# A change to a kernel

A Trainium2 kernel in raw Bass. Each change is traced through the code before it is run; then its result is given, and at the end why.

## The inputs

The reference program's inputs, by name, type and shape:

~~~text
x: float32 [4, 256, 256]
fside_BxSxS_0: float32 [4, 256, 256]
cond_512: float32 [4, 64]
L0_cond_w: float32 [256]
L0_cond_u: float32 [256]
L0_attn_W: float32 [256, 256]
L0_attn_g1: float32 [16]
L0_attn_g2: float32 [16]
L0_attn_g3: float32 [16]
L0_cond2_w: float32 [256]
L0_cond2_u: float32 [256]
L0_ffn_weight: bfloat16 [256, 256]
L0_ffn_bias: bfloat16 [256]
L1_cond_w: float32 [256]
L1_cond_u: float32 [256]
L1_attn_w_q: float32 [256, 256]
L1_attn_w_k: float32 [256, 256]
L1_attn_w_v: float32 [256, 256]
L1_attn_w_o: float32 [256, 256]
L1_cond2_w: float32 [256]
L1_cond2_u: float32 [256]
L1_ffn_w1: float32 [1024, 256]
L1_ffn_w2: float32 [256, 1024]
~~~

## The kernel

This version passes the check below. Parts that the changes do not touch are left out, as marked.

~~~python
from contextlib import ExitStack
import numpy as np
import concourse.bass as bass
from concourse import mybir
ALU = mybir.AluOpType
ACT = mybir.ActivationFunctionType
AX = mybir.AxisListType.X
F32 = mybir.dt.float32
BF16 = mybir.dt.bfloat16
F16 = mybir.dt.float16
UP = 1024.0
FP8 = mybir.dt.float8e4
P = 128
B, T, C = 4, 256, 256
HALF = C // P
TT = T // P
SEG = HALF * T
N = B * SEG
H, D = 16, 16
SLOT = 32
CH = 4
PAIRS = H // 2
# ... lines 23 to 27 left out
EPS_Q8 = 1e-6
# ... lines 29 to 33 left out
STEPS = [
    "cond_sum", "cond_tanh", "decay_exp", "ek_raw", "ekv_done", "decay_ready", "decay_edge", "prep_done",
    "pool_chain", "dve_chain", "act_chain", "pads_set",
    "m_done", "mv_done", "scan_done", "den_early", "num_early", "mid_added0", "mid_added1", "mid_added2", "back_added0", "back_added1",
    "back_added2", "ln_done", "rec_done", "gate_ready",
    "tanh_done", "a_done", "x_done",
    "proj0_done", "sq0_done", "ss0_done", "rs0_done", "k0_done", "v0_done", "ktr0_done", "kT0_done", "qT0_done",
# ... lines 41 to 47 stand in the diff
    "xqtr_done", "xqT_done", "hid_done", "relu_done", "rowscale_done", "sqr_done", "hq_done", "hqtr_done",
    "hqT_done", "ffn1_done", "res_done", "stored0", "stored1",
]
def build(nc, xT_d, kT_d, vec_d, cond_d, gains_d, gcol_d, attn0_d, ffn0_d, bias0_d, attn1_d, w1_d, w2_d,
          ident_d, rope_d, out_d):
    ctx = ExitStack()
    with ctx:
        def sb(name, shape, dt=F32):
            return ctx.enter_context(nc.sbuf_tensor(name, shape, dt))
        S = {n: ctx.enter_context(nc.semaphore(n)) for n in LOADS + STEPS}
        xT = sb("xT", [P, N])
        kT = sb("kT", [P, N])
        sg = sb("sg", [P, N])
# ... lines 61 to 63 left out
        G = [sb(f"G{l}", [P, N]) for l in range(LAYERS)]
# ... lines 65 to 79 left out
        ident = sb("ident", [P, P])
        identb = sb("identb", [P, P], BF16)
# ... lines 82 to 92 left out
        w8 = sb("w8", [P, HALF, C], BF16)
        w8q = sb("w8q", [P, HALF, C], FP8)
        bias8 = sb("bias8", [P, HALF], BF16)
        rope = sb("rope", [P, TT, 2, D])
        kp = sb("kp", [P, 2, 2 * TT * H, SLOT])
# ... lines 98 to 108 left out
        rs = sb("rs", [P, TT * H])
        pm = cond[:, 2, 0:B]
        sc8 = cond[:, 2, 8:16]
# ... lines 112 to 123 left out
        rot1 = [G[1][:, i * SEG:(i + 1) * SEG].rearrange("p (h d) -> p h d", d=D) for i in range(2)]
        rot2 = [G[1][:, (2 + i) * SEG:(3 + i) * SEG].rearrange("p (h d) -> p h d", d=D) for i in range(2)]
# ... lines 126 to 143 left out
        PM = ctx.enter_context(nc.psum_tensor("PM", [P, 2, 512], F32))
        PO = ctx.enter_context(nc.psum_tensor("PO", [P, 2, 512], F32))
        def seg(b, lo=0, n=SEG):
            return slice(b * SEG + lo, b * SEG + lo + n)
        def wkv_at(n):
# ... lines 149 to 155 stand in the diff
            return [n for at, n in WKV1.items() if at + lag == p]
        def exps(slots):
            return (slots + 1) // 2 + slots // 2 * 2 * TT
        def added(n):
            return 16 * len([m for m in range(EARLY, n + 1) if m % RING == n % RING])
        def vt_col(buf, row):
            return vt[:, buf, row, :]
# ... lines 163 to 174 stand in the diff
        @block.sync
        def _(sp):
            for b in range(B):
                sp.dma_start(kT[:, seg(b)], kT_d[:, seg(b)]).then_inc(S[f"ld_k{b}"], 16)
# ... lines 179 to 181 left out
            for b in range(B):
                sp.dma_start(xT[:, seg(b)], xT_d[:, seg(b)]).then_inc(S[f"ld_x{b}"], 16)
            sp.dma_start(w0[:], attn0_d).then_inc(S["ld_attn0"], 16)
            sp.dma_start(ident[:], ident_d).then_inc(S["ld_ident"], 16)
            sp.dma_start(gains[:], gains_d.partition_broadcast(P)).then_inc(S["ld_gains"], 16)
            sp.dma_start(gcol[:], gcol_d).then_inc(S["ld_gcol"], 16)
            sp.dma_start(w8[:], ffn0_d).then_inc(S["ld_ffn0"], 16)
            sp.dma_start(bias8[:], bias0_d).then_inc(S["ld_ffn0"], 16)
            sp.dma_start(rope[:], rope_d).then_inc(S["ld_rope"], 16)
            sp.wait_ge(S["a_done"], B)
# ... lines 192 to 202 left out
        def _(pool):
            count = [0]
            def link(ins):
                count[0] += 1
                ins.then_inc(S["pool_chain"], 1)
                pool.wait_ge(S["pool_chain"], count[0])
            def wkv(n):
                l, b, r = wkv_at(n)
                pool.wait_ge(S["mv_done"], n + 1)
                pool.wait_ge(S["scan_done"], 4 * n + 2)
                nc.gpsimd.dma_start(fwd[:, r], mid[:, r], accum_op=ALU.add).then_inc(S[f"mid_added{r}"], 16)
                pool.wait_ge(S[f"mid_added{r}"], added(n))
                pool.wait_ge(S["scan_done"], 4 * n + 4)
                nc.gpsimd.dma_start(fwd[:, r], bwd[:, r], accum_op=ALU.add).then_inc(S[f"back_added{r}"], 16)
            def v_rows(b):
# ... lines 218 to 220 left out
                nc.gpsimd.tensor_tensor(vt[:, b % 2, :, 0:D], kp[:, b % 2, 0:TT * H, 0:D],
                                        gains[:, 2, None, :].broadcast_to([P, TT * H, D]),
                                        ALU.mult).then_inc(S["v0_done"], 1)
# ... lines 224 to 228 left out
            nc.gpsimd.tensor_scalar(fb[:], cth[:], 0.05, 0.45, ALU.mult, ALU.add).then_inc(S["decay_ready"], 1)
            link(nc.gpsimd.tensor_scalar(dtf[:], cth[:], 0.25, 0.75, ALU.mult, ALU.add))
            pool.wait_ge(S["decay_exp"], 2)
            for l in range(LAYERS):
                nc.gpsimd.tensor_tensor(dec[:, l], dw[:, l, None, :].broadcast_to([P, B, HALF]),
                                        dtf[:, :, None].broadcast_to([P, B, HALF]),
                                        ALU.mult).then_inc(S["decay_ready"], 1)
            nc.gpsimd.memset(kp[:, 0], 0.0).then_inc(S["pads_set"], 1)
            nc.gpsimd.memset(kp[:, 1], 0.0).then_inc(S["pads_set"], 1)
# ... lines 238 to 240 left out
            for p in range(B * PAIRS):
                if p % PAIRS == 4 and p // PAIRS + 1 < B:
                    v_rows(p // PAIRS + 1)
                for n in steps0(p, 0):
                    wkv(n)
# ... lines 246 to 248 left out
            kq, kk = slice(0, TT * H), slice(TT * H, 2 * TT * H)
            pool.wait_ge(S["pv0_done"], B * CH)
            nc.gpsimd.memset(vt[:, :, :, D:2 * D], 1.0).then_inc(S["v_ones"], 1)
            link(nc.gpsimd.memset(kp[:, 0, kk, :], 0.0))
            link(nc.gpsimd.memset(kp[:, :, kk, D:D + 1], 1.0))
            link(nc.gpsimd.memset(kp[:, :, :, D + 1:D + 1 + TT], 0.0))
            for u in range(TT):
# ... lines 256 to 276 stand in the diff
            def tanh(s, b):
                if s == 0:
                    act.wait_ge(S[f"ld_x{b}"], 16)
                else:
                    act.wait_ge(S["x_done"], B * (s - 1) + b + 1)
                if s == 1:
                    act.wait_ge(S["proj0_done"], b + 1)
                if s == 2:
                    act.wait_ge(S["xq8_done"], b + 1)
                if s == 3:
                    act.wait_ge(S["vproj_done"], b + 1)
                nc.scalar.activation(sg[:, seg(b)], xT[:, seg(b)], ACT.Tanh, scale=0.5).then_inc(S["tanh_done"], 1)
            def prepare(n):
                l, b, r = wkv_at(n)
                if RING <= n < RING + EARLY:
                    act.wait_ge(S["den_early"], n - RING + 1)
                elif n >= RING + EARLY:
                    act.wait_ge(S[f"mid_added{r}"], added(n - RING))
                for h in range(HALF):
                    nc.scalar.activation(mid[:, r, 0, h * T:(h + 1) * T], kT[:, seg(b, h * T, T)], ACT.Exp,
# ... lines 297 to 301 left out
                nc.scalar.activation(DT[n % 2][:, 0:SEG].rearrange("p (h t) -> p h t", t=T)[:, :, 1:T],
                                     dec[:, l, b, :, None].broadcast_to([P, HALF, T - 1]),
                                     ACT.Copy).then_inc(S["prep_done"], 1)
            def wkv(n):
                l, b, r = wkv_at(n)
                if n < EARLY:
                    act.wait_ge(S["den_early"], n + 1)
                else:
                    act.wait_ge(S[f"back_added{r}"], added(n))
                nc.scalar.activation(fwd[:, r, 0], fwd[:, r, 0], ACT.Ln, bias=lnmin[:]).then_inc(S["ln_done"], 1)
                act.wait_ge(S["ln_done"], n + 1)
                nc.scalar.activation(fwd[:, r, 0], fwd[:, r, 0], ACT.Exp, scale=-1.0).then_inc(S["rec_done"], 1)
            for b in range(B):
                act.wait_ge(S[f"ld_k{b}"], 16)
                nc.scalar.activation(ek[:, seg(b)], kT[:, seg(b)], ACT.Exp).then_inc(S["ek_raw"], 1)
# ... lines 317 to 332 left out
            def rms(b):
# ... lines 334 to 337 left out
                nc.scalar.activation(sq, PM[:, 0, :], ACT.Square).then_inc(S["sq0_done"], 1)
# ... lines 339 to 345 left out
            def kT_copy(b):
                act.wait_ge(S["ktr0_done"], b + 1)
                if b >= 2:
                    act.wait_ge(S["qk0_done"], PAIRS * (b - 1))
                rows = PM[:].rearrange("p k (c t) -> p (k c) t", t=T)
                nc.scalar.activation(khigh[b % 2], rows, ACT.Copy).then_inc(S["kT0_done"], 1)
                nc.scalar.activation(qhigh[b % 2], rows, ACT.Copy, scale=gq[:]).then_inc(S["kT0_done"], 1)
            def yT_copy(b, turned, used, done):
# ... lines 354 to 356 left out
                nc.scalar.activation(yT[:], PM[:, 1, :].rearrange("p (h t) -> p h t", h=HALF),
                                     ACT.Copy).then_inc(S[done], 1)
            def rows_copy(q, ready, used, done):
# ... lines 360 to 362 left out
                nc.scalar.activation(yc[:, q % 2], PO[:, q % 2, 0:T], ACT.Copy).then_inc(S[done], 1)
            rms(0)
            wkv(1)
            act.wait_ge(S["gains_done"], 1)
            kT_copy(0)
            for p in range(SLOTS0):
                b, j = divmod(p, PAIRS)
                for n in steps0(p, 6):
                    wkv(n)
                for n in steps0(p, -1):
                    prepare(n)
                if p < B * PAIRS:
# ... lines 375 to 390 left out
                    rows_copy(p // 2 - 2, "pv0_done", "turned0_done", "rows0_done")
                if j == 2 and b + 1 < B:
                    rms(b + 1)
                if j == 5 and b + 1 < B:
# ... lines 395 to 407 stand in the diff
                act.wait_ge(S["wscale_done"], 1)
                w = (w1f, w2f)[n]
                nc.scalar.activation(w, w, ACT.Copy, scale=wsc[:, 4 + n:5 + n],
                                     bias=ROUND).then_inc(S["wround_done"], 1)
            def hqT_copy(t):
# ... lines 413 to 415 left out
                nc.scalar.activation(hqT[t % 2], PO[:, 0, :].bitcast(BF16), ACT.Copy,
# ... lines 417 to 422 left out
            def x3_copy(b):
                act.wait_ge(S["tok_done"], b + 1)
                nc.scalar.activation(x3tok[b], PM[:, 1, :].rearrange("p (u c) -> p u c", u=TT),
                                     ACT.Copy).then_inc(S["x3_done"], 1)
            for p in SLOTS1:
                b, j = p // PAIRS, p % PAIRS
                for t in ffn1_tiles(p, 4):
                    hqT_copy(t)
                for n in steps1(p, 6):
                    wkv(n)
# ... lines 433 to 435 left out
                if j == 0 and 2 <= b <= B + 1:
                    tanh(3, b - 2)
# ... lines 438 to 441 left out
                if 0 <= p < B * PAIRS:
                    if p >= 4:
                        act.wait_ge(S["pv1_done"], (p - 4) // 2 + 1)
                    for i in range(2):
                        act.wait_ge(S["s1_done"], 2 * p + i + 1)
                        nc.scalar.activation(E[:, p % 4, i, 0:384], PS[:, i, 0:384], ACT.Exp,
# ... lines 448 to 455 stand in the diff
                    if bb >= 3:
                        act.wait_ge(S["pv1_done"], CH * (bb - 2))
                    nc.scalar.activation(vt[:, bb % 3, :, 0:D], PM[:, 0, :].rearrange("p (h d) -> p h d", d=D),
# ... lines 459 to 473 stand in the diff
                    if bb >= 2:
                        act.wait_ge(S["mx_mm_done"], PAIRS * (bb - 1))
                    nc.scalar.activation(kTb[bb % 2], PM[:].rearrange("p k (c t) -> p (k c) t", t=T),
                                         ACT.Copy).then_inc(S["kTb_done"], 1)
                    nc.scalar.activation(kT1[bb % 3][:], PM[:].rearrange("p k (c t) -> p (k c) t", t=T),
                                         ACT.Copy).then_inc(S["kT1_done"], 1)
                if j == 5 and 0 <= b + 1 < B:
                    bb = b + 1
                    act.wait_ge(S["qre_done"], bb + 1)
                    if bb >= 2:
                        act.wait_ge(S["s1_done"], 2 * PAIRS * (bb - 1))
                    nc.scalar.activation(qT1[bb % 2][:, :, :], PM[:].rearrange("p k (c t) -> p (k c) t", t=T),
# ... lines 486 to 489 left out
        def _(dve):
            count = [0]
            def link(ins):
                count[0] += 1
                ins.then_inc(S["dve_chain"], 1)
                dve.wait_ge(S["dve_chain"], count[0])
            def gate(n):
                l, b, r = wkv_at(n)
                dve.wait_ge(S["rec_done"], n + 1)
                if n < EARLY:
                    dve.wait_ge(S["num_early"], n + 1)
                nc.vector.scalar_tensor_tensor(G[l][:, seg(b)], fwd[:, r, 0], 1e8, fwd[:, r, 1], ALU.min,
                                               ALU.mult).then_inc(S["gate_ready"], 1)
            def inputs(n):
                l, b, r = wkv_at(n)
                if l == 0:
                    dve.wait_ge(S["ek_raw"], b + 1)
                    dve.wait_ge(S["decay_ready"], 1)
                    link(nc.vector.tensor_scalar(vf[:, seg(b)], kT[:, seg(b)], fb[:, b:b + 1], None, ALU.mult))
                    link(nc.vector.tensor_scalar(ek[:, seg(b)], ek[:, seg(b)], EXP30, None, ALU.min))
                    nc.vector.tensor_tensor(ekv[:, seg(b)], ek[:, seg(b)], vf[:, seg(b)],
                                            ALU.mult).then_inc(S["ekv_done"], 1)
                dve.wait_ge(S["prep_done"], 3 * (n + 1))
                nc.vector.scalar_tensor_tensor(mid[:, r, 0], mid[:, r, 0], EXP30, ek[:, seg(b)], ALU.min,
                                               ALU.subtract).then_inc(S["m_done"], 1)
                dve.wait_ge(S["m_done"], n + 1)
                nc.vector.tensor_tensor(mid[:, r, 1], mid[:, r, 0], vf[:, seg(b)], ALU.mult).then_inc(S["mv_done"], 1)
                if n >= RING:
                    dve.wait_ge(S["gate_ready"], n + 1 - RING)
                dve.wait_ge(S["ekv_done"], b + 1)
            def ahead(n, i):
                l, b, r = wkv_at(n)
                src = (ek, ekv)[i]
                nc.vector.tensor_tensor_scan(fwd[:, r, i], DT[n % 2][:, 0:SEG], src[:, seg(b)], 0.0, ALU.mult,
                                             ALU.add).then_inc(S["scan_done"], 1)
            def behind(n, i):
                l, b, r = wkv_at(n)
                src = (ek, ekv)[i]
                nc.vector.tensor_tensor_scan(bwd[:, r, i][:, ::-1], DT[n % 2][:, 1:SEG + 1][:, ::-1],
                                             src[:, seg(b)][:, ::-1], 0.0, ALU.mult,
                                             ALU.add).then_inc(S["scan_done"], 1)
            def summed(n, i, done):
# ... lines 532 to 535 left out
                nc.vector.tensor_tensor(fwd[:, r, i], fwd[:, r, i], mid[:, r, i], ALU.add).then_inc(S[done], 1)
            def wkv(steps, p):
                for n in steps(p, 0):
                    inputs(n)
                for n in steps(p, 1):
                    for i in range(2):
                        ahead(n, i)
                for n in steps(p, 2):
                    for i in range(2):
                        behind(n, i)
            def gated(s, b):
                dve.wait_ge(S["tanh_done"], B * s + b + 1)
                dve.wait_ge(S["gate_ready"], B * s + b + 1)
                nc.vector.scalar_tensor_tensor(sg[:, seg(b)], sg[:, seg(b)], 1.0, G[s][:, seg(b)], ALU.add,
                                               ALU.mult).then_inc(S["a_done"], 1)
            def normed(b):
                dve.wait_ge(S["sq0_done"], b + 1)
                nc.vector.tensor_reduce(ss[:], sq.rearrange("p (h d) -> p h d", d=D), AX, ALU.add).then_inc(S["ss0_done"], 1)
# ... lines 554 to 564 left out
            def low_parts(b):
                dve.wait_ge(S["kT0_done"], 2 * b + 2)
                rows = PM[:].rearrange("p k (c t) -> p (k c) t", t=T)
                nc.vector.scalar_tensor_tensor(khl[b % 2], khigh[b % 2], gcol[:, 2:3], rows, ALU.mult,
                                               ALU.add).then_inc(S["qT0_done"], 1)
                nc.vector.scalar_tensor_tensor(qlow[b % 2], rows, gq[:], qhigh[b % 2], ALU.mult,
                                               ALU.subtract).then_inc(S["qT0_done"], 1)
            def residual(done, n, s, b):
                dve.wait_ge(S[done], n)
                nc.vector.tensor_tensor(xT[:, seg(b)], PM[:, 1, :], xT[:, seg(b)], ALU.add).then_inc(S["x_done"], 1)
            dve.wait_ge(S["ld_cond"], 16)
            nc.vector.tensor_reduce(csum[:], cond[:], AX, ALU.add).then_inc(S["cond_sum"], 1)
# ... lines 577 to 593 left out
            link(nc.vector.reciprocal(gq[:], gmax[:]))
            link(nc.vector.tensor_scalar(gq[:], gq[:], gcol[:, 0:1], gcol[:, 1:2], ALU.mult, ALU.mult))
            nc.vector.tensor_scalar(gains[:, 2], gains[:, 2], 1 / UP, None, ALU.mult).then_inc(S["gains_done"], 1)
            inputs(1)
            ahead(1, 0)
# ... lines 599 to 601 left out
            ahead(1, 1)
# ... lines 603 to 606 left out
            def sums(p):
                q = p // 2
                dve.wait_ge(S["e0_done"], exps(p + 1))
                ins = nc.vector.tensor_reduce(rsum[:, q % 2, 0:2, :],
                                              E[:, p % 4].rearrange("p i (v t) -> p i v t", v=TT), AX, ALU.add)
                ins.then_inc(S["sums_done"], 1)
            def v_over_sums(q):
# ... lines 614 to 616 left out
                link(nc.vector.reciprocal(rrec[:, q % 4], rsum[:, q % 2]))
                if c == 0:
                    dve.wait_ge(S["v0_done"], b + 1)
                rows = vt[:, b % 2].rearrange("p (v h) e -> p v h e", v=TT)[:, :, 4 * c:4 * c + 4, :]
                nc.vector.tensor_tensor(rows[:, :, :, D:2 * D], rows[:, :, :, 0:D],
                                        rrec[:, q % 4].rearrange("p g v -> p v g")[:, :, :, None]
                                        .broadcast_to([P, TT, 4, D]), ALU.mult).then_inc(S["vcols_done"], 1)
            def group_out(q):
                b, c = divmod(q, CH)
                rows = PO[:, q % 2, T:2 * T].rearrange("p (u g e) -> p u g e", u=TT, g=4)
# ... lines 627 to 629 left out
                link(nc.vector.tensor_tensor(ytmp[:], rows[:, :, :, 0:D],
                                             rrec[:, q % 4].rearrange("p g u -> p u g")[:, :, :, None]
                                             .broadcast_to([P, TT, 4, D]), ALU.mult))
                if b >= 1 and c == 0:
# ... lines 634 to 643 stand in the diff
                    v_over_sums(p // 2 - 1)
                if p % 2 == 0 and 0 <= p // 2 - 3 < B * CH:
                    group_out(p // 2 - 3)
                if j == 0 and b + 1 < B:
                    gated(0, b + 1)
# ... lines 649 to 654 left out
                wkv(steps0, p)
                if p == 2:
                    dve.wait_ge(S["ld_ffn0"], 32)
                    dve.wait_ge(S["ld_ident"], 16)
# ... lines 659 to 676 stand in the diff
            for b in range(B):
                dve.wait_ge(S["y8_done"], b + 1)
                for h in range(HALF):
# ... lines 680 to 697 stand in the diff
                if j == 0:
                    dve.wait_ge(S["qtr_done"], b + 1)
                for u, (lo, hi) in enumerate(((0, P), (P, 3 * P))):
                    at0 = max_bank(n)
                    nc.vector.tensor_reduce(kp[:, b % 2, u * H + 2 * j:u * H + 2 * j + 2, D], PS[:, at0:at0 + 2, lo:hi], AX,
                                            ALU.max, negate=True).then_inc(S["negmax_done"], 1)
            def heads_out(q):
                b, c = divmod(q, CH)
                rows = PO[:, q % 2, T:2 * T].rearrange("p (u g e) -> p u g e", u=TT, g=4)
                dve.wait_ge(S["turned1_done"], q + 1)
                link(nc.vector.reciprocal(rrec[:, q % 4].rearrange("p g u -> p u g"), rows[:, :, :, D]))
                if b >= 1 and c == 0:
                    dve.wait_ge(S["ytr1_done"], b)
                nc.vector.tensor_tensor(ytok[:, :, c * 64:(c + 1) * 64].rearrange("p u (g d) -> p u g d", g=4),
                                        rows[:, :, :, 0:D],
                                        rrec[:, q % 4].rearrange("p g u -> p u g")[:, :, :, None]
                                        .broadcast_to([P, TT, 4, D]), ALU.mult).then_inc(S["y1_done"], 1)
            def weight_abs():
                dve.wait_ge(S["ld_w1"], 16)
                link(nc.vector.tensor_reduce(wsc[:, 0:1], w1f, AX, ALU.add, apply_absolute_value=True))
                dve.wait_ge(S["ld_w2"], 16)
                nc.vector.tensor_reduce(wsc[:, 1:2], w2f, AX, ALU.add,
                                        apply_absolute_value=True).then_inc(S["wabs_done"], 1)
            def weight_scale():
                dve.wait_ge(S["wsum_done"], 1)
                link(nc.vector.tensor_scalar(wsc[:, 2:4], PM[:, 0, 0:2], 1.0 / (HID * C), EPS_BIT, ALU.mult,
                                             ALU.max))
                nc.vector.reciprocal(wsc[:, 4:6], wsc[:, 2:4]).then_inc(S["wscale_done"], 1)
            def weight_ternary(n):
                w, q = ((w1f, w1q), (w2f, w2q))[n]
                dve.wait_ge(S["wround_done"], n + 1)
                link(nc.vector.tensor_scalar(q, w, -ROUND, 1.0, ALU.add, ALU.min))
                nc.vector.tensor_scalar(q, q, -1.0, None, ALU.max).then_inc(S["wq_done"], 1)
            def quantise(b):
# ... lines 732 to 735 left out
                a = PM[:, 0, :].rearrange("p (u c) -> p u c", u=TT)
                link(nc.vector.tensor_reduce(f[:, 0], a, AX, ALU.max, apply_absolute_value=True))
# ... lines 738 to 740 left out
                for u in range(TT):
                    link(nc.vector.tensor_scalar(xrnd[b % 2][:, u], a[:, u], f[:, 3, u:u + 1], ROUND, ALU.mult,
                                                 ALU.add))
                nc.vector.tensor_scalar(xqb[b % 2], xrnd[b % 2], -ROUND, 127.0, ALU.add,
                                        ALU.min).then_inc(S["xqb_done"], 1)
                link(nc.vector.tensor_scalar(f[:, 4], f[:, 1], wsc[:, 2:3], 1.0 / 127.0, ALU.mult, ALU.mult))
                link(nc.vector.tensor_tensor(f[:, 5], f[:, 4], f[:, 4], ALU.mult))
            def xqT_copy(b):
                dve.wait_ge(S["xqtr_done"], b + 1)
                nc.vector.tensor_copy(xqT[b].rearrange("p u k t -> p (u k t)"),
                                      PM[:, 0, 0:SEG // 2].bitcast(BF16)).then_inc(S["xqT_done"], 1)
# ... lines 752 to 759 left out
            def row_scales(t):
# ... lines 761 to 763 left out
                link(nc.vector.tensor_tensor(f[:, 7], f[:, 6], f[:, 6], ALU.mult))
                link(nc.vector.tensor_scalar(f[:, 8], f[:, 7], f[:, 5], EPS_BIT, ALU.mult, ALU.max))
                link(nc.vector.reciprocal(f[:, 9], f[:, 8]))
                link(nc.vector.tensor_scalar(f[:, 10], f[:, 9], f[:, 5], 127.0, ALU.mult, ALU.mult))
                link(nc.vector.tensor_scalar(f[:, 11], f[:, 8], wsc[:, 3:4], 1.0 / 127.0, ALU.mult, ALU.mult))
            def hidden_q(t):
# ... lines 770 to 773 left out
                nc.vector.tensor_scalar(hqb[t % 2], hsq[t % 2], fs[:, b, 10, u:u + 1], 128.0, ALU.mult,
                                        ALU.add).then_inc(S["hq_done"], 1)
            def final(t):
                b, u = divmod(t, TT)
                dve.wait_ge(S["ffn1_done"], t + 1)
                dve.wait_ge(S["x3_done"], b + 1)
                if t >= 2:
# ... lines 781 to 786 stand in the diff
                    final(t)
                if j == 0 and 2 <= b <= B + 1:
                    residual("out1_done", b - 1, 2, b - 2)
                if j == 1 and 2 <= b <= B + 1:
                    gated(3, b - 2)
                if j == 3 and 2 <= b <= B + 1:
                    quantise(b - 2)
                if j == 5 and 2 <= b <= B + 1:
                    xqT_copy(b - 2)
                for t in ffn1_tiles(p, 1):
                    relu(t)
# ... lines 798 to 810 stand in the diff
                    weight_scale()
                if 0 <= p + LEAD < B * PAIRS:
                    negmax(p + LEAD)
                if p % 2 == 0 and 0 <= p // 2 - 3 < B * CH:
# ... lines 815 to 819 left out
                wkv(steps1, p)
        @block.tensor
        def _(pe):
            def project0(b):
                pe.wait_ge(S["a_done"], b + 1)
                if b == 0:
                    pe.wait_ge(S["ld_attn0"], 16)
                else:
                    pe.wait_ge(S["qT0_done"], 2 * b)
                for u in range(TT):
                    for k in range(HALF):
                        ins = nc.tensor.matmul(PM[:, 0, u * C:(u + 1) * C], sg[:, seg(b, k * T + u * P, P)],
                                               w0[:, 0, k, :], start=(k == 0), stop=(k == HALF - 1))
                ins.then_inc(S["proj0_done"], 1)
            def turn(b, first, done, wait):
                for s, n in wait:
                    pe.wait_ge(S[s], n)
                for c in range(CH):
                    for u in range(TT):
                        src = kp[:, b % 2, first + u * H + 4 * c:first + u * H + 4 * c + 4, :]
                        at = (c % 2) * T + u * P
                        ins = nc.tensor.transpose(PM[:, c // 2, at:at + P], src.rearrange("p g s -> p (g s)"), ident[:])
                ins.then_inc(S[done], 1)
            def scores0(p):
                b, j = divmod(p, PAIRS)
                c = j // 2
                if j == 0:
                    pe.wait_ge(S["qT0_done"], 2 * b + 2)
                if p >= 2:
                    pe.wait_ge(S["e0_done"], exps(p - 1))
                for u in range(TT):
                    for i in range(2):
                        r = SLOT * (2 * (j % 2) + i)
                        for n, q in enumerate((qhigh, qlow)):
# ... lines 854 to 857 left out
            def values0(q):
# ... lines 859 to 862 left out
                for v in range(TT):
                    for g in range(4):
                        ins = nc.tensor.matmul(PO[SLOT * g:SLOT * (g + 1), q % 2, 0:T], vt[:, b % 2, v * H + 4 * c + g, :],
# ... lines 866 to 868 left out
            def turn_rows(q, ready, done):
                pe.wait_ge(S[ready], q + 1)
                for u in range(TT):
                    ins = nc.tensor.transpose(PO[:, q % 2, T + u * P:T + (u + 1) * P], yc[:, q % 2, u * P:(u + 1) * P],
                                              ident[:])
                ins.then_inc(S[done], 1)
            def turn_y(b, done, wait):
                for s, n in wait:
                    pe.wait_ge(S[s], n)
                for h in range(HALF):
                    for u in range(TT):
                        ins = nc.tensor.transpose(PM[:, 1, h * T + u * P:h * T + (u + 1) * P],
                                                  ytok[:, u, h * P:(h + 1) * P], ident[:])
                ins.then_inc(S[done], 1)
            def project_out(w, ready, n, done):
                pe.wait_ge(S[ready], n)
                for o in range(HALF):
                    for k in range(HALF):
# ... lines 887 to 892 stand in the diff
            for p in range(SLOTS0):
                b, j = divmod(p, PAIRS)
                if p < B * PAIRS:
                    scores0(p)
# ... lines 897 to 901 left out
                    project0(b + 1)
                if j == 4 and b + 1 < B:
                    turn(b + 1, 0, "ktr0_done", [("k0_done", b + 2)] + ([("x_done", b - 1)] if b >= 2 else []))
                if j == 6 and 1 <= b <= B:
# ... lines 906 to 917 stand in the diff
                for o in range(HALF):
                    for k in range(HALF):
# ... lines 920 to 925 stand in the diff
                    pe.wait_ge(S["ld_attn1"], 16)
                if b == 1:
                    pe.wait_ge(S["kT1_done"], 1)
                if b >= 2:
                    pe.wait_ge(S["qT1_done"], b - 1)
                for u in range(TT):
                    for k in range(HALF):
                        ins = nc.tensor.matmul(PM[:, u, :], sg[:, seg(b, k * T + u * P, P)],
                                               w1a[:, k, 0:2, :].rearrange("p n c -> p (n c)"),
                                               start=(k == 0), stop=(k == HALF - 1))
                    ins.then_inc(S["qkproj_done"], 1)
            def project_v(b):
                pe.wait_ge(S["rope_done"], TT * b + 1)
                for u in range(TT):
                    for k in range(HALF):
                        ins = nc.tensor.matmul(PM[:, 0, u * C:(u + 1) * C], sg[:, seg(b, k * T + u * P, P)],
                                               w1a[:, k, 2, :], start=(k == 0), stop=(k == HALF - 1))
                ins.then_inc(S["vproj_done"], 1)
            ROWS = D + 1 + TT
            def maxima(n):
                b, j = divmod(n, PAIRS)
                c = j // 2
                if j == 0:
                    pe.wait_ge(S["kTb_done"], b + 1)
                    pe.wait_ge(S["qTb_done"], b + 1)
# ... lines 951 to 963 left out
            def scores1(p):
                b, j = divmod(p, PAIRS)
# ... lines 966 to 982 left out
            def values1(q):
                b, c = divmod(q, CH)
                pe.wait_ge(S["e1_done"], 4 * q + 4)
                if c == 0:
                    pe.wait_ge(S["v1_done"], b + 1)
                    pe.wait_ge(S["v_ones"], 1)
# ... lines 989 to 996 left out
            def token_rows(b):
                pe.wait_ge(S["a_done"], 3 * B + b + 1)
# ... lines 999 to 1004 left out
                for n, tile in enumerate((sg, xT)):
                    for u in range(TT):
                        for k in range(HALF):
                            at = u * C + k * P
                            ins = nc.tensor.transpose(PM[:, n, at:at + P], tile[:, seg(b, k * T + u * P, P)], ident[:])
                ins.then_inc(S["tok_done"], 1)
            def turn_x(b):
                pe.wait_ge(S["xqb_done"], b + 1)
                for u in range(TT):
                    for k in range(HALF):
                        at = (u * HALF + k) * P
# ... lines 1016 to 1018 left out
            def hidden(t):
# ... lines 1020 to 1022 left out
                if t == 0:
                    pe.wait_ge(S["e1_done"], 2 * B * PAIRS)
                if t == 1:
                    pe.wait_ge(S["negmax_done"], 2 * B * PAIRS)
# ... lines 1027 to 1034 left out
            def turn_hidden(t):
# ... lines 1036 to 1040 left out
                for k in range(HID // P):
                    ins = nc.tensor.transpose(PO[:, 0, :].bitcast(BF16)[:, k * P:(k + 1) * P],
                                              hqb[t % 2][:, k * P:(k + 1) * P], identb[:])
                ins.then_inc(S["hqtr_done"], 1)
            def down(t):
# ... lines 1046 to 1049 left out
                for k in range(HID // P):
                    ins = nc.tensor.matmul(PO[:, 1, u * C:(u + 1) * C], hqT[t % 2][:, k * P:(k + 1) * P], w2q[:, k * C:(k + 1) * C],
                                           start=(k == 0), stop=(k == HID // P - 1))
                ins.then_inc(S["ffn1_done"], 1)
            for p in SLOTS1:
                b, j = p // PAIRS, p % PAIRS
                if 0 <= p < B * PAIRS:
                    scores1(p)
                if 0 <= p + LEAD < B * PAIRS:
                    maxima(p + LEAD)
                if p == 15:
                    pe.wait_ge(S["wabs_done"], 1)
                    pe.wait_ge(S["pads_set"], 4)
                    pe.wait_ge(S["qT1_done"], B - 1)
                    nc.tensor.matmul(PM[:, 0, 0:2], ones[:], wsc[:, 0:2], start=True, stop=True)\
                        .then_inc(S["wsum_done"], 1)
                if p % 2 == 1 and 0 <= (p - 5) // 2 < B * CH:
# ... lines 1067 to 1080 stand in the diff
                    turn_x(b - 2)
                if j == 5 and 0 <= b + 1 < B:
                    turn(b + 1, 0, "qre_done", [("negmax_done", 2 * PAIRS * (b + 2)), ("kT1_done", min(b + 3, B))]
                         + ([("wscale_done", 1)] if b >= 2 else [])
# ... lines 1085 to 1142 left out
~~~

## The check

Each version is built for the chip and then run in the instruction-level simulator with its race detector on. The run must end, and the outputs must be finite and agree with the reference within bounds. A version can fail by a data race, a semaphore race, a deadlock, NaN or inf, wrong values, a read of memory that it has not written, or a refusal by the build. The simulator fills memory that was never written with NaN and refuses most reads of bytes that still belong to an earlier tile. The race detector takes semaphore waits and drains, with what follows from them, as order. Queue order serves between TensorE's matmuls and transposes, except in the row-tile case below; on another engine it does not order a compute instruction's write after an earlier compute instruction's read, whatever the distance. It also counts as data races, when nothing orders them, two engines on one PSUM bank and 32-partition quadrant, reads included; two matmuls from different row tiles of one tiling mode into one bank and quadrant; and two Pool instructions in which different Q7 cores both read or both write the same 16 partitions, the cores being counted from each operand's start partition. A wait on an engine's compute instruction covers its earlier compute instructions. Most reads of SBUF or PSUM bytes last written under another tensor's name are refused, padding included.

## Change 1, to the kernel above

~~~diff
--- before.py
+++ after.py
@@ -41,7 +41,7 @@
     "gains_done", "ln_bias","qk0_done", "e0_done", "sums_done", "pv0_done", "y0_done", "ytr0_done", "yT0_done",
     "out0_done", "vcols_done", "rows0_done", "turned0_done",
     "amax_done", "w8max_done", "w8bc_done", "w8_done", "xmax_done", "xbc_done", "xq8_done", "ffn0_done", "y8_done",
-    "qkproj_done", "vproj_done", "v_ones", "rope_done", "qkp_done", "v1_done", "qtr_done", "qTb_done", "ktr_done",
+    "qkproj_done", "vproj_done", "v_ones", "rope_done", "qkp_done", "padq_done", "v1_done", "qtr_done", "qTb_done", "ktr_done",
     "kT1_done", "kTb_done", "mx_mm_done", "negmax_done", "qre_done", "qT1_done", "s1_done", "e1_done",
     "pv1_done", "rows1_done", "turned1_done", "y1_done", "ytr1_done", "yT1_done", "out1_done",
     "wabs_done", "wsum_done", "wscale_done", "wround_done", "wq_done", "tok_done", "x3_done", "xqb_done",
@@ -149,7 +149,7 @@
             return n // B, n % B, n % RING
         EARLY = 2
         WKV0 = {4 * i: EARLY + i for i in range(PAIRS)}
-        WKV1 = {4 * i - 14: EARLY + PAIRS + i for i in range(6)}
+        WKV1 = {-18: 10, -12: 11, -6: 12, -2: 13, 2: 14, 5: 15}
         def steps0(p, lag):
             return [n for at, n in WKV0.items() if at + lag == p]
         def steps1(p, lag):
@@ -163,12 +163,18 @@
         def head_rows(c, g):
             return 4 * c + g
         SLOTS0 = B * PAIRS + 9
+        AT_QK = (-16, -12, 0, 8)
+        AT_V = (-15, -11, 1, 9)
+        AT_Q = (-14, -10, 2, 10)
+        AT_K = (-13, -9, 3, 11)
         TILES = B * TT
         FFN1_SLOT = [B * PAIRS + 2 + t + (6 if t >= TILES - TT else 0) for t in range(TILES)]
         SLOTS1 = range(-2 * PAIRS, FFN1_SLOT[-1] + 7)
         LEAD = 11
         def max_bank(n):
             return 2 if n >= LEAD or (LEAD - n) % 2 == 0 else 0
+        def due(slots, p):
+            return [i for i, at in enumerate(slots) if at == p]
         def ffn1_tiles(p, lag):
             return [t for t in range(TILES) if FFN1_SLOT[t] + lag == p]
         block = ctx.enter_context(nc.Block())
@@ -256,21 +262,16 @@
                 at = D + 1 + u
                 link(nc.gpsimd.memset(kp[half[1], :, TT * H + u * H:TT * H + (u + 1) * H, at:at + 1], BLOCKED))
                 link(nc.gpsimd.memset(kp[half[0], :, u * H:(u + 1) * H, at:at + 1], 1.0))
+            for b in range(2):
+                nc.gpsimd.memset(kp[:, b, kq, D:D + 1], 0.0).then_inc(S["padq_done"], 1)
+            wkv(10)
             for p in SLOTS1:
-                b, j = p // PAIRS + 2, p % PAIRS
                 for n in steps1(p, 0):
                     wkv(n)
-                if j == 1 and b < B:
-                    if b >= 2:
-                        pool.wait_ge(S["qre_done"], b - 1)
-                    link(nc.gpsimd.memset(kp[:, b % 2, kq, D:D + 1], 0.0))
-                    for u in range(TT):
-                        pool.wait_ge(S["rope_done"], TT * b + u + 1)
-                        for n, rows in enumerate((kq, kk)):
-                            dst = kp[:, b % 2, rows, :][:, u * H:(u + 1) * H, 0:D]
-                            nc.gpsimd.tensor_tensor(dst, rot1[u][:, n * H:(n + 1) * H, :],
-                                                    rot2[u][:, n * H:(n + 1) * H, :],
-                                                    ALU.add).then_inc(S["qkp_done"], 1)
+                if p in AT_V[2:]:
+                    b = AT_V.index(p)
+                    pool.wait_ge(S["qre_done"], b - 1)
+                    nc.gpsimd.memset(kp[:, b % 2, kq, D:D + 1], 0.0).then_inc(S["padq_done"], 1)
         @block.scalar
         def _(act):
             nc.scalar.preload_act_table_set("exp_and_others")
@@ -395,13 +396,16 @@
                     kT_copy(b + 1)
                 if j == 7 and 1 <= b <= B:
                     yT_copy(b - 1, "ytr0_done", "out0_done", "yT0_done")
-            for b in range(B):
-                tanh(1, b)
+                if p == B * PAIRS + 3:
+                    for bb in range(B - 1):
+                        tanh(1, bb)
+            tanh(1, B - 1)
             for b in range(B):
                 act.wait_ge(S["ffn0_done"], b + 1)
                 nc.scalar.activation(y8[:, b], PS[:, b, :], ACT.Copy, scale=sc8[:, 5:6]).then_inc(S["y8_done"], 1)
-            for b in range(B):
-                tanh(2, b)
+                if b >= 1:
+                    tanh(2, b - 1)
+            tanh(2, B - 1)
             prepare(min(WKV1.values()))
             nc.scalar.preload_act_table_set("natural_log_exp_and_others")
             def weight_round(n):
@@ -448,8 +452,7 @@
                                              scale=QSCALE).then_inc(S["e1_done"], 1)
                 if p % 2 == 0 and 0 <= p // 2 - 2 < B * CH:
                     rows_copy(p // 2 - 2, "pv1_done", "turned1_done", "rows1_done")
-                if j == 1 and b + 2 < B:
-                    bb = b + 2
+                for bb in due(AT_V, p):
                     if bb == 0:
                         act.wait_ge(S["pv0_done"], B * CH)
                     act.wait_ge(S["vproj_done"], bb + 1)
@@ -459,15 +462,13 @@
                                          ACT.Copy).then_inc(S["v1_done"], 1)
                 if j == 7 and 1 <= b <= B:
                     yT_copy(b - 1, "ytr1_done", "out1_done", "yT1_done")
-                if j == 2 and b + 2 < B:
-                    bb = b + 2
+                for bb in due(AT_Q, p):
                     act.wait_ge(S["qtr_done"], bb + 1)
                     if bb >= 2:
                         act.wait_ge(S["mx_mm_done"], PAIRS * (bb - 1))
                     nc.scalar.activation(qTb[bb % 2], PM[:].rearrange("p k (c t) -> p (k c) t", t=T),
                                          ACT.Copy).then_inc(S["qTb_done"], 1)
-                if j == 3 and b + 2 < B:
-                    bb = b + 2
+                for bb in due(AT_K, p):
                     act.wait_ge(S["ktr_done"], bb + 1)
                     if bb >= 3:
                         act.wait_ge(S["s1_done"], 2 * PAIRS * (bb - 2))
@@ -634,10 +635,25 @@
                     dve.wait_ge(S["ytr0_done"], b)
                 nc.vector.tensor_tensor(ytok[:, :, c * 64:(c + 1) * 64].rearrange("p u (g d) -> p u g d", g=4),
                                         rows[:, :, :, D:2 * D], ytmp[:], ALU.add).then_inc(S["y0_done"], 1)
+            def gated_max(b):
+                gated(1, b)
+                dve.wait_ge(S["a_done"], B + b + 1)
+                link(nc.vector.tensor_reduce(pm[:, b:b + 1], sg[:, seg(b)], AX, ALU.max, apply_absolute_value=True))
+            def weight8():
+                dve.wait_ge(S["w8bc_done"], 1)
+                link(nc.vector.tensor_reduce(sc8[:, 2:3], PM[:, 0, 0:P], AX, ALU.max))
+                link(nc.vector.tensor_scalar(sc8[:, 2:3], sc8[:, 2:3], EPS_Q8, None, ALU.max))
+                link(nc.vector.reciprocal(sc8[:, 6:7], sc8[:, 2:3]))
+                nc.vector.tensor_scalar(w8q[:], w8[:], sc8[:, 6:7], None, ALU.mult,
+                                        saturate=False).then_inc(S["w8_done"], 1)
             for p in range(SLOTS0):
                 b, j = divmod(p, PAIRS)
                 if j == 6 and b + 1 < B:
                     low_parts(b + 1)
+                if p == (B - 1) * PAIRS + 1:
+                    weight8()
+                if B * PAIRS + 5 <= p < 2 * B + B * PAIRS:
+                    gated_max(p - B * PAIRS - 5)
                 if 1 <= p <= B * PAIRS and (p - 1) % 2 == 0:
                     sums(p - 1)
                 if p % 2 == 0 and 0 <= p // 2 - 1 < B * CH:
@@ -659,18 +675,13 @@
                     link(nc.vector.tensor_copy(identb[:], ident[:]))
                     nc.vector.tensor_reduce(sc8[:, 0:1], w8[:].rearrange("p h c -> p (h c)"), AX, ALU.max,
                                             apply_absolute_value=True).then_inc(S["w8max_done"], 1)
-            for b in range(B):
-                gated(1, b)
-                dve.wait_ge(S["a_done"], B + b + 1)
-                link(nc.vector.tensor_reduce(pm[:, b:b + 1], sg[:, seg(b)], AX, ALU.max, apply_absolute_value=True))
+            gated_max(B - 1)
             nc.vector.tensor_reduce(sc8[:, 1:2], pm[:], AX, ALU.max).then_inc(S["xmax_done"], 1)
             dve.wait_ge(S["xbc_done"], 1)
-            link(nc.vector.tensor_reduce(sc8[:, 2:4], PM[:, 0, 0:2 * P].rearrange("p (n q) -> p n q", n=2), AX, ALU.max))
-            link(nc.vector.tensor_scalar(sc8[:, 2:4], sc8[:, 2:4], EPS_Q8, None, ALU.max))
-            link(nc.vector.tensor_tensor(sc8[:, 5:6], sc8[:, 2:3], sc8[:, 3:4], ALU.mult))
-            link(nc.vector.reciprocal(sc8[:, 6:8], sc8[:, 2:4]))
-            nc.vector.tensor_scalar(w8q[:], w8[:], sc8[:, 6:7], None, ALU.mult,
-                                    saturate=False).then_inc(S["w8_done"], 1)
+            link(nc.vector.tensor_reduce(sc8[:, 3:4], PM[:, 0, 0:P], AX, ALU.max))
+            link(nc.vector.tensor_scalar(sc8[:, 3:4], sc8[:, 3:4], EPS_Q8, None, ALU.max))
+            nc.vector.tensor_tensor(sc8[:, 5:6], sc8[:, 2:3], sc8[:, 3:4], ALU.mult)
+            link(nc.vector.reciprocal(sc8[:, 7:8], sc8[:, 3:4]))
             for b in range(B):
                 nc.vector.tensor_scalar(xq8[:, seg(b)], sg[:, seg(b)], sc8[:, 7:8], None,
                                         ALU.mult, saturate=False).then_inc(S["xq8_done"], 1)
@@ -680,18 +691,28 @@
                     link(nc.vector.tensor_scalar(y8[:, b, h * T:(h + 1) * T], y8[:, b, h * T:(h + 1) * T],
                                                  bias8[:, h:h + 1], None, ALU.add))
                 nc.vector.tensor_tensor(xT[:, seg(b)], xT[:, seg(b)], y8[:, b], ALU.add).then_inc(S["x_done"], 1)
+                if 1 <= b <= 2:
+                    gated(2, b - 1)
             def rotary(b, u):
                 ps = PM[:, u, :].rearrange("p (h d) -> p h d", d=D)
                 dve.wait_ge(S["qkproj_done"], TT * b + u + 1)
+                if b >= 2:
+                    dve.wait_ge(S["qre_done"], b - 1)
                 if b >= 1:
                     dve.wait_ge(S["qkp_done"], 2 * (TT * (b - 1) + u + 1))
                 rows, hd = 2 * H, D // 2
-                link(nc.vector.tensor_tensor(rot1[u], ps, rope[:, u, 0, None, :].broadcast_to([P, rows, D]), ALU.mult))
-                link(nc.vector.tensor_tensor(rot2[u][:, :, 0:hd], ps[:, :, hd:D],
-                                             rope[:, u, 1, None, 0:hd].broadcast_to([P, rows, hd]), ALU.mult))
+                nc.vector.tensor_tensor(rot1[u], ps, rope[:, u, 0, None, :].broadcast_to([P, rows, D]), ALU.mult)
+                nc.vector.tensor_tensor(rot2[u][:, :, 0:hd], ps[:, :, hd:D],
+                                        rope[:, u, 1, None, 0:hd].broadcast_to([P, rows, hd]), ALU.mult)
                 nc.vector.tensor_tensor(rot2[u][:, :, hd:D], ps[:, :, 0:hd],
                                         rope[:, u, 1, None, hd:D].broadcast_to([P, rows, hd]),
                                         ALU.mult).then_inc(S["rope_done"], 1)
+                dve.wait_ge(S["rope_done"], TT * b + u + 1)
+                dve.wait_ge(S["padq_done"], b + 1)
+                for n in range(2):
+                    nc.vector.tensor_tensor(kp[:, b % 2, (n * TT + u) * H:(n * TT + u + 1) * H, 0:D],
+                                            rot1[u][:, n * H:(n + 1) * H, :], rot2[u][:, n * H:(n + 1) * H, :],
+                                            ALU.add).then_inc(S["qkp_done"], 1)
             def negmax(n):
                 b, j = divmod(n, PAIRS)
                 dve.wait_ge(S["mx_mm_done"], n + 1)
@@ -781,6 +802,9 @@
                     dve.wait_ge(S[f"stored{t % 2}"], 16 * (t // 2))
                 nc.vector.scalar_tensor_tensor(otile[:, t % 2], PO[:, 1, u * C:(u + 1) * C], fs[:, b, 11, u:u + 1], x3tok[b][:, u],
                                                ALU.mult, ALU.add).then_inc(S["res_done"], 1)
+            inputs(10)
+            for i in range(2):
+                ahead(10, i)
             for p in SLOTS1:
                 b, j = p // PAIRS, p % PAIRS
                 for t in ffn1_tiles(p, 6):
@@ -798,13 +822,13 @@
                     row_scales(t)
                 for t in ffn1_tiles(p, 2):
                     hidden_q(t)
-                if j == 0 and b + 2 < B:
-                    gated(2, b + 2)
-                if j == 0 and b + 2 < B:
-                    if b == -2:
+                if p in (-3, 5):
+                    gated(2, 2 + (p + 3) // PAIRS)
+                for bb in due(AT_QK, p):
+                    if bb == 0:
                         dve.wait_ge(S["ld_rope"], 16)
                     for u in range(TT):
-                        rotary(b + 2, u)
+                        rotary(bb, u)
                 if p == 12:
                     weight_abs()
                 if p == 15:
@@ -887,6 +911,9 @@
                         ins = nc.tensor.matmul(PM[:, 1, o * T:(o + 1) * T], w[:, k, o * P:(o + 1) * P], yT[:, k, :],
                                                start=(k == 0), stop=(k == HALF - 1))
                 ins.then_inc(S[done], 1)
+            def heat(bank, n):
+                for _ in range(n):
+                    nc.tensor.matmul(bank, identb[:], identb[:, None, :].broadcast_to([P, 4, P]), start=True, stop=True)
             project0(0)
             pe.wait_ge(S["ld_ident"], 16)
             turn(0, 0, "ktr0_done", [("k0_done", 1)])
@@ -906,12 +933,16 @@
                     turn_y(b - 1, "ytr0_done", [("y0_done", CH * b), ("qT0_done", 2 * min(b + 2, B))])
                 if j == 7 and 1 <= b <= B:
                     project_out(w0[:, 1], "yT0_done", b, "out0_done")
-            pe.wait_ge(S["w8max_done"], 1)
+                if p == (B - 1) * PAIRS:
+                    pe.wait_ge(S["qT0_done"], 2 * B)
+                    pe.wait_ge(S["w8max_done"], 1)
+                    nc.tensor.matmul(PM[:, 0, 0:P], sc8[:, 0:1].broadcast_to([P, P]), ident[:],
+                                     start=True, stop=True).then_inc(S["w8bc_done"], 1)
+            heat(PO[:, 0, :], 8)
             pe.wait_ge(S["xmax_done"], 1)
-            for n in range(2):
-                ins = nc.tensor.matmul(PM[:, 0, n * P:(n + 1) * P], sc8[:, n:n + 1].broadcast_to([P, P]), ident[:],
-                                       start=True, stop=True)
-            ins.then_inc(S["xbc_done"], 1)
+            nc.tensor.matmul(PM[:, 0, 0:P], sc8[:, 1:2].broadcast_to([P, P]), ident[:],
+                             start=True, stop=True).then_inc(S["xbc_done"], 1)
+            heat(PO[:, 0, :], 3)
             pe.wait_ge(S["w8_done"], 1)
             for b in range(B):
                 pe.wait_ge(S["xq8_done"], b + 1)
@@ -920,6 +951,7 @@
                         ins = nc.tensor.matmul(PS[:, b, o * T:(o + 1) * T], w8q[:, k, o * P:(o + 1) * P],
                                                xq8[:, seg(b, k * T, T)], start=(k == 0), stop=(k == HALF - 1))
                 ins.then_inc(S["ffn0_done"], 1)
+            heat(PO[:, 0, :], 4)
             def project_qk(b):
                 pe.wait_ge(S["a_done"], 2 * B + b + 1)
                 if b == 0:
@@ -1067,14 +1099,14 @@
                     turn_rows((p - 5) // 2, "rows1_done", "turned1_done")
                 if p % 2 == 1 and 0 <= (p - 3) // 2 < B * CH:
                     values1((p - 3) // 2)
-                if j == 0 and b + 2 < B:
-                    project_qk(b + 2)
-                if j == 1 and b + 2 < B:
-                    project_v(b + 2)
-                if j == 2 and b + 2 < B:
-                    turn(b + 2, 0, "qtr_done", [("qkp_done", 2 * TT * (b + 3)), ("v1_done", b + 3)])
-                if j == 3 and b + 2 < B:
-                    turn(b + 2, TT * H, "ktr_done", [("qTb_done", b + 3)])
+                for bb in due(AT_QK, p):
+                    project_qk(bb)
+                for bb in due(AT_V, p):
+                    project_v(bb)
+                for bb in due(AT_Q, p):
+                    turn(bb, 0, "qtr_done", [("qkp_done", 2 * TT * (bb + 1)), ("padq_done", bb + 1), ("v1_done", bb + 1)])
+                for bb in due(AT_K, p):
+                    turn(bb, TT * H, "ktr_done", [("qTb_done", bb + 1)])
                 if j == 2 and 2 <= b <= B + 1:
                     token_rows(b - 2)
                 if j == 4 and 2 <= b <= B + 1:
~~~

### Trace

1. Hunks in order.
 - `STEPS`: new semaphore `padq_done`.
 - `WKV1` becomes `{-18: 10, -12: 11, -6: 12, -2: 13, 2: 14, 5: 15}`.
 - `AT_QK`, `AT_V`, `AT_Q`, `AT_K` and `due` are new slot tables.
 - Pool: rotary adds removed; two pad memsets, `wkv(10)`, and later pad memsets for b = 2, 3 (`kp`, `padq_done`).
 - ACT: `tanh(1, 0..2)` moved to slot 35; `tanh(2, b-1)` interleaved with the `y8` copies; the three copies of `vt`, `qTb`, `kTb` keyed by `due`.
 - DVE: `gated_max` at slots 37 to 39, `weight8` at slot 25 (`sc8`, `w8q`, PM bank 0); `gated(2, ...)` moved; `rotary` now adds into `kp`; `inputs(10)` and `ahead(10, i)` precede the loop.
 - PE: `heat` on PO bank 0; weight-maximum broadcast at slot 24; the projections and turns keyed by `due`.

2. Weight broadcast. PE at p=24 waits `qT0_done` 8 and `w8max_done` 1, then writes `PM[:, 0, 0:P]`. `low_parts(3)` runs at p=22 (`j == 6`, b=2) and gives the eighth increment, so the last read of PM bank 0 by `low_parts` is over. DVE reads that bank in `weight8` at p=25, after `w8bc_done`. The later write, after `xmax_done`, follows that read, because `xmax_done` comes from a later DVE instruction. Turns of y and the output projection use `PM[:, 1]`, another bank. Closed.

3. `sc8[:, 5:6]` lost its `link`. Could ACT read it early as the `y8` scale? ACT waits `ffn0_done`, PE before that waits `xq8_done`, which a later DVE instruction raises; a wait on an instruction covers the earlier ones. The next reciprocal touches only columns 3 and 7. Closed.

4. `gated_max(b)` at p = 37, 38, 39 gives b = 0, 1, 2. It waits `tanh_done` 5 to 7; ACT issues these at p = 35 after `x_done` 1 to 3 and `proj0_done`. `out0_done` for batch 2 comes at PE p = 31. The residual's slot in layer 0 is left out; nothing printed makes a loop there. `gated_max` waits `a_done` before reading `sg`. Closed as far as the printed lines go.

5. `heat(PO[:, 0, :], 8)`. Do readers of PO bank 0 remain? PE at p=38 runs `turn_y(3)` after `y0_done` 16, which covers all `group_out` reads; `turn_rows` waited `rows0_done`, covering ACT's copies. `identb` is written by DVE before `w8max_done`, which PE waited at p=24. The output has 512 fp32, one bank; the moving operand is 4 × 128 bf16. Both are within the limits the Trainium skill gives for PSUM and the tensor engine. Closed.

6. ACT and DVE around `y8`. ACT: copy 0, copy 1, `tanh(2, 0)` (needs `x_done` 5, from DVE b=0), copy 2, and so on. DVE b=1 waits `y8_done` 2, raises `x_done` 6, then `gated(2, 0)` waits `tanh_done` 9, which ACT reaches right after copy 1. At b=2, `gated(2, 1)` waits `tanh_done` 10, after copy 2. No circle.

7. First trips of the new WKV1. `prepare(10)` precedes the ACT loop, `inputs(10)` and `ahead(10, i)` precede the DVE loop, Pool calls `wkv(10)` before its loop. Lag 2 of slot -18 is -16, the first slot of `SLOTS1`, so `behind(10)` runs there. Pool `wkv(10)` waits `scan_done` 44. In DVE's p=-16, `rotary(0, u)` comes before `wkv(steps1, p)` and waits `padq_done` 1. Pool raised `padq_done` to 2 before `wkv(10)`. Closed for b=0; `rotary(1, u)` at -12 needs 2 and is met too.

8. `rotary` itself. The three multiplies have no `link`, but the adds follow `dve.wait_ge(S["rope_done"], TT * b + u + 1)`, whose instruction covers the two earlier ones. Rewriting `rot1[u]` at b=1, u=0 waits `qkp_done` 2, the adds of b=0, u=0. `kp[:, 0]` is rewritten at b=2 after `qre_done` 1, from PE at p=-3. Pad column D and columns 0:D do not overlap. Closed as to order of memory.

9. The third pad: who raises `padq_done` to 3, and when? `AT_QK = (-16, -12, 0, 8)`, so DVE runs `rotary(2, 0)` at p=0, and it stops at `dve.wait_ge(S["padq_done"], b + 1)`, value 3. The count stands at 2 from the two initial memsets. The third increment is under `if p in AT_V[2:]`; `AT_V[2:]` is (1, 9), so Pool issues it at its p=1 with `b = AT_V.index(1)` = 2.

10. What does Pool pass before p=1? At p=-2, `steps1(-2, 0)` is [13], so Pool runs `wkv(13)`. It waits `mv_done` 14 and `scan_done` 54, adds `mid`, waits `mid_added1`, then `pool.wait_ge(S["scan_done"], 4 * n + 4)`, that is 56. A wait on the Pool queue holds everything after it, the memset at p=1 included.

11. Where do scans 55 and 56 come from? On DVE, `wkv(steps, p)` runs `behind(n, i)` for `steps(p, 2)`. `at + lag == p` with at = -2, lag = 2 gives p=0. The DVE loop body at p=0 reaches `for bb in due(AT_QK, p)` with `rotary(bb, u)` first; `wkv(steps1, p)` is the last line of the slot. Before `behind(13)` DVE has made at most 4 × 13 + 2 = 54 scans: `ahead(13)` at p=-1 is in, `ahead(14)` is at p=3.

12. The circle is therefore: DVE at p=0 in `rotary(2, 0)` waits `padq_done` 3; that memset sits behind Pool's wait for `scan_done` 56; that needs `behind(13, 0)` and `behind(13, 1)`, which sit behind DVE's wait. No other printed line raises `padq_done`, and only `ahead` and `behind` raise `scan_done`. Could the count reach 56 by another n? Step 11 shows it could not. The cycle does not depend on timing.

13. Is the fourth batch alike? `rotary(3)` at p=8 needs `padq_done` 4 from Pool p=9; Pool's last `wkv(15)` at p=5 needs `behind(15)` at p=7, earlier than p=8. That one would close. Only the third batch stalls.

14. Remaining places. PE `project_qk(2)` at p=0 needs `qT1_done` 1, from ACT p=-3: met. `turn(0, ..., "qre_done")` at p=-3 needs `kT1_done` 2, from ACT p=-9, and `negmax_done` 16, from `negmax(7)` at p=-4: met. `maxima(0)` at p=-11 needs the copies of slots -14 and -13: met. Ring distance: names `mid_added0` to `mid_added2` give three slots, and `inputs(15)` at p=5 needs gate 12, whose step began at -6; no stall seen.

15. Weighing: the layer-0 changes and the first two batches close, and no race appears in the printed lines. The stall of steps 9 to 12 is met on every schedule, at slot 0 of the second loop. The forecast is a deadlock between Pool and DVE over `padq_done` and `scan_done`.

Verdict before the run: it deadlocks (chance of passing: 3 in 100).

### Result

The version deadlocked.

~~~text
DeadlockException: Deadlock detected!
simulate(): machine quiescent with 45 timeline(s) still parked — deadlock:
  core 0 I-1669: parked on SemWait { wait: SyncWait { sync_type: semaphore, id: 184, ant_name: Some("padq_done"), wait_mode: sem_ge_imm, wait_value: Some(3), wait_reg: None }, receive_overhead_ns: 7 }
  core 0 I-213: parked on SemWait { wait: SyncWait { sync_type: semaphore, id: 133, ant_name: Some("scan_done"), wait_mode: sem_ge_imm, wait_value: Some(56), wait_reg: None }, receive_overhead_ns: 8 }
  core 0 I-2947: parked on SemWait { wait: SyncWait { sync_type: semaphore, id: 192, ant_name: Some("negmax_done"), wait_mode: sem_ge_imm, wait_value: Some(24), wait_reg: None }, receive_overhead_ns: 29 }
[cut]
~~~

## Trying a fix

Steps 9 to 12 found it. I-1669 is parked on `padq_done` 3, the wait of `rotary(2, 0)`; I-213 is parked on `scan_done` 56, the wait in Pool's `wkv(13)`. The third pad memset has to precede `wkv(13)` in Pool's queue. The message is cut.

~~~diff
--- before.py
+++ after.py
@@ -267,10 +267,10 @@
             wkv(10)
             for p in SLOTS1:
+                if p in (-2, 6):
+                    b = 2 + (p + 2) // PAIRS
+                    pool.wait_ge(S["qre_done"], b - 1)
+                    nc.gpsimd.memset(kp[:, b % 2, kq, D:D + 1], 0.0).then_inc(S["padq_done"], 1)
                 for n in steps1(p, 0):
                     wkv(n)
-                if p in AT_V[2:]:
-                    b = AT_V.index(p)
-                    pool.wait_ge(S["qre_done"], b - 1)
-                    nc.gpsimd.memset(kp[:, b % 2, kq, D:D + 1], 0.0).then_inc(S["padq_done"], 1)
         @block.scalar
         def _(act):
~~~

Pool issues the third pad before `wkv(13)`. Its wait, `qre_done` 1, comes from PE at p=-3 and needs `negmax_done` 16 from DVE at p=-4, where `behind(12)` also runs; none of these needs `wkv(13)`. The fourth follows `wkv(15)`, whose scans end at p=7, before `rotary(3, 0)` at p=8. The `qre_done` wait still protects the pad bytes. The remaining risk is a race that the deadlock hid, likely in left-out lines. Chance of passing: 80 in 100.

The patched version passed the check.

The run confirms that the patched order completes without a deadlock or a reported race; it was not run on a chip. The patch cures the fault: `rotary` still waits for its pads, and the third and fourth pads still wait for `qre_done`. It adds one order: `wkv(13)` now also stands behind the third pad memset and its wait for `qre_done` 1. Moving the fourth memset from p=9 to p=6 leaves Pool's order as it was, since `wkv(15)` at p=5 is the last WKV step and precedes it either way. No other printed place shows the slip.

## Why change 1 failed

The deciding rule is that a wait holds all later work on its queue. It follows from the code's in-order queues and from the message. Before the change Pool did both the pad memset and the rotary adds, and DVE's `rotary` waited on Pool only for adds of an earlier batch, so no wait in `rotary` stood on the current batch's pad. A chip would hang too: the Trainium skill's page on debugging hangs lists an unsatisfiable set of semaphore waits (not run).

The trace in hindsight. Steps 9 to 12 decided it, and they hold.

Step 4 rested partly on the residual's slot, which is left out. Step 14 took the ring of three from the semaphore names, since `RING` is left out. The failing run stopped before most of slot 0's later work, but the patched version keeps those lines and passed, so the simulator accepts them; for a chip that is not run.

To carry over. When a producer and its consumer stand on different in-order queues, whether or not slot tables place them, list what the producer's queue must pass before the producing line, and check that none of those waits needs work standing behind the consumer's wait. Here the memset at p=1 stood behind a WKV wait that only DVE slot 0 could meet.
